# A change to a kernel

A Trainium2 kernel in Tile for eight cores. Each change is traced through the code before it is run; then its result is given, and at the end why.

## The inputs

From the reference program:

~~~python
kernel_name = 'mk_conv_seq_d2_conv_nchw256_cc1be4'
~~~

The reference program's inputs, by name, type and shape, before any split over the cores:

~~~text
x: bfloat16 [32, 256, 32, 32]
L0_conv_Wg: bfloat16 [128, 256]
L0_conv_bg: bfloat16 [128]
L0_conv_Wth: bfloat16 [128, 256]
L0_conv_bth: bfloat16 [128]
L0_conv_Wph: bfloat16 [128, 256]
L0_conv_bph: bfloat16 [128]
L0_conv_Ww: bfloat16 [256, 128]
L0_conv_bw: bfloat16 [256]
L0_conv_gamma: bfloat16 [256]
L0_conv_beta: bfloat16 [256]
L1_conv_weights: bfloat16 [256, 256, 3, 3]
L1_conv_gamma: bfloat16 [256]
L1_conv_beta: bfloat16 [256]
~~~

## The kernel

This version passes the check below.

~~~python
import ml_dtypes
import numpy as np
from concourse import mybir
from concourse.libnrt import (
    PhysicalAddress,
    get_dma_mask_from_physical,
    logical_to_physical_core_id,
)
BF16 = mybir.dt.bfloat16
F16 = mybir.dt.float16
F32 = mybir.dt.float32
AF = mybir.ActivationFunctionType
ALU = mybir.AluOpType
ET = mybir.EngineType
AX = mybir.AxisListType
GROUPS = [list(range(8))]
J = 4
HW = 1024
PW = 34
EPS = 1e-5
O_X = 0
O_U = 16384
O_YP = 28672
O_REC = 36864
O_P = 36864
O_TH = 69632
O_PH = 73728
O_G = 77824
O_YN = 81984
O_SGN = 90112
O_HS = 99328
O_UP = 108544
O_RAW = 117760
O_A = 127232
O_YC = 136576
O_V = 153664
def input_shard_spec():
    return {"x": (("core_a", "core_b", "hbm"), None, None, None)}
def kernel(tc, ins, outs):
    nc = tc.nc
    out = outs[0]
    x_in = ins["x"]
    eye = np.eye(128, dtype=np.float32)
    sel4_np = np.tile(np.eye(4, dtype=np.float32) / 8.0, (8, 1))
    sel2_np = np.tile(np.eye(2, dtype=np.float32) / 8.0, (8, 1))
    ident_d = nc.inline_tensor(eye, name="c_ident")
    identb_d = nc.inline_tensor(eye.astype(ml_dtypes.bfloat16), name="c_identb")
    sel4_d = nc.inline_tensor(sel4_np, name="c_sel4")
    sel2_d = nc.inline_tensor(sel2_np, name="c_sel2")
    with (
        tc.sbuf_pool(name="misc", bufs=1) as misc,
        tc.sbuf_pool(name="main", bufs=1) as main,
    ):
        xt = [main.tile([128, 2, HW], BF16, name=f"x{j}", offset=O_X + j * 4096) for j in range(J)]
        wsm = misc.tile([128, 3, 256], BF16, name="wsm")
        ww = misc.tile([128, 2, 128], BF16, name="ww")
        ident = misc.tile([128, 128], F32, name="ident")
        identb = misc.tile([128, 128], BF16, name="identb")
        identh = misc.tile([128, 128], F16, name="identh")
        sel4 = misc.tile([32, 4], F32, name="sel4")
        sel2 = misc.tile([16, 2], F32, name="sel2")
        vecb = misc.tile([128, 12], BF16, name="vecb")
        vec = misc.tile([128, 12], F32, name="vec")
        raw = [main.tile([128, 2304], BF16, name=f"raw{h}", offset=O_RAW + h * 4608) for h in range(2)]
        def xview(j):
            return x_in[j].rearrange("(k p) h w -> p k (h w)", p=128)
        nc.scalar.dma_start(out=identb[:], in_=identb_d[:, :])
        for i, n in enumerate(("L0_conv_Wth", "L0_conv_Wph", "L0_conv_Wg")):
            nc.scalar.dma_start(out=wsm[:, i, :], in_=ins[n][:, :])
        for k in range(2):
            nc.sync.dma_start(out=xt[0][:, k, :], in_=xview(0)[:, k, :])
        with nc.allow_non_contiguous_dma("small vectors"):
            for c, n in ((0, "L0_conv_bth"), (1, "L0_conv_bph"), (2, "L0_conv_bg")):
                nc.gpsimd.dma_start(out=vecb[:, c : c + 1], in_=ins[n].rearrange("(p o) -> p o", o=1))
        nc.gpsimd.dma_start(out=ident[:], in_=ident_d[:, :])
        nc.scalar.dma_start(out=ww[:], in_=ins["L0_conv_Ww"].rearrange("(k p) c -> p k c", p=128))
        nc.sync.dma_start(out=xt[1][:], in_=xview(1))
        wv = ins["L1_conv_weights"].rearrange("(k p) i a b -> k p (i a b)", p=128)
        for h in range(2):
            nc.sync.dma_start(out=raw[h][:], in_=wv[h])
        nc.sync.dma_start(out=xt[2][:], in_=xview(2))
        nc.sync.dma_start(out=xt[3][:], in_=xview(3))
        with nc.allow_non_contiguous_dma("small vectors"):
            for c, n in (
                (4, "L0_conv_gamma"),
                (6, "L0_conv_beta"),
                (8, "L1_conv_gamma"),
                (10, "L1_conv_beta"),
            ):
                nc.sync.dma_start(out=vecb[:, c : c + 2], in_=ins[n].rearrange("(k p) -> p k", p=128))
            nc.sync.dma_start(out=sel4[:], in_=sel4_d[:, :])
            nc.sync.dma_start(out=sel2[:], in_=sel2_d[:, :])
        nc.vector.tensor_copy(vec[:, 0:3], vecb[:, 0:3])
        nc.vector.tensor_copy(identh[:], identb[:])
        mhalf = misc.tile([128, 2], F32, name="mhalf")
        nc.gpsimd.memset(mhalf[:], -0.5)
        st1 = misc.tile([128, 2, 8, 6], F32, name="st1")
        mv1 = misc.tile([128, 2, 2], F32, name="mv1")
        ms1 = misc.tile([128, 2, 2], F32, name="ms1")
        snd1 = misc.tile([4, 128], F32, name="snd1")
        rcv1 = misc.tile([32, 128], F32, name="rcv1")
        gl1 = misc.tile([128, 4], F32, name="gl1")
        s1 = misc.tile([128, 2], F32, name="s1")
        t1 = misc.tile([128, 2], F32, name="t1")
        tmp1 = misc.tile([128, 4], F32, name="tmp1")
        asum = misc.tile([128, 2], F32, name="asum")
        alpha = misc.tile([128, 2], F32, name="alpha")
        wT = misc.tile([128, 6, 128], BF16, name="wT")
        wwT = misc.tile([128, 2, 128], BF16, name="wwT")
        yc = [main.tile([128, HW], F16, name=f"yc{j}", offset=O_YC + j * 2048) for j in range(J)]
        U = main.tile([128, 2, 12, 256], BF16, name="U", offset=O_U)
        sgn = [main.tile([128, 9, 256], BF16, name=f"sgn{h}", offset=O_SGN + h * 4608) for h in range(2)]
        hs = [main.tile([128, 9, 256], BF16, name=f"hs{h}", offset=O_HS + h * 4608) for h in range(2)]
        up = [main.tile([128, 2, 3, 256], BF16, name=f"up{h}", offset=O_UP + h * 3072) for h in range(2)]
        e02 = main.tile([128, 2, 3, 256], BF16, name="e02", offset=O_UP + 6144)
        def prep_weights(h):
            nc.scalar.activation(
                sgn[h][:].rearrange("p t i -> p i t"), raw[h][:].rearrange("p (i t) -> p i t", t=9), AF.Sign
            )
            nc.vector.tensor_reduce(asum[:, h : h + 1], raw[h][:], AX.X, ALU.add, apply_absolute_value=True)
            nc.vector.tensor_scalar_mul(alpha[:, h : h + 1], asum[:, h : h + 1], 1.0 / 2304.0)
            nc.gpsimd.tensor_scalar_mul(hs[h][:], sgn[h][:], 0.5)
            nc.gpsimd.tensor_tensor(e02[:, h], hs[h][:, 0:3], hs[h][:, 6:9], ALU.add)
            nc.gpsimd.tensor_tensor(up[h][:, 0], e02[:, h], hs[h][:, 3:6], ALU.add)
            nc.gpsimd.tensor_tensor(up[h][:, 1], e02[:, h], hs[h][:, 3:6], ALU.subtract)
        def utrans(ps_tile, h, k, grp, eng):
            pt = ps_tile(BF16, 1024)
            for e in range(6):
                kk, kx = grp * 2 + e // 3, e % 3
                isl = slice(k * 128, (k + 1) * 128)
                if kk == 0:
                    src = sgn[h][:, kx, isl]
                elif kk == 3:
                    src = sgn[h][:, 6 + kx, isl]
                else:
                    src = up[h][:, kk - 1, kx, isl]
                nc.tensor.transpose(pt[:, e * 128 : (e + 1) * 128], src, identb[:])
            dst = U[:, k, grp * 6 : grp * 6 + 6, h * 128 : (h + 1) * 128]
            srcp = pt[:, :768].rearrange("p (e o) -> p e o", o=128)
            if eng == "v":
                nc.vector.tensor_copy(dst, srcp)
            else:
                nc.scalar.copy(dst, srcp)
        with tc.psum_pool(name="psA", bufs=1) as psA:
            def mm(dtype=F32, n=512):
                return psA.tile([128, n], dtype, name="mm", tag="mm", bufs=4)
            pw = mm(BF16, 1024)
            for i in range(3):
                for k in range(2):
                    q = i * 2 + k
                    nc.tensor.transpose(pw[:, q * 128 : (q + 1) * 128], wsm[:, i, k * 128 : (k + 1) * 128], identb[:])
            nc.vector.tensor_copy(wT[:].rearrange("p a b -> p (a b)"), pw[:, :768])
            th, ph, gT, P, yn = {}, {}, {}, {}, {}
            def qkv(j):
                b = j % 2
                th[j] = main.tile([128, HW], F16, name=f"th{j}", offset=O_TH + b * 2048)
                ph[j] = main.tile([128, HW], F16, name=f"ph{j}", offset=O_PH + b * 2048)
                gT[j] = main.tile([128, 8, 129], F16, name=f"g{j}", offset=O_G + b * 2080)
                for n in range(2):
                    for dst, wi, bi in ((ph[j], 1, 1), (th[j], 0, 0)):
                        ps = mm()
                        for k in range(2):
                            nc.tensor.matmul(
                                ps[:], wT[:, wi * 2 + k, :], xt[j][:, k, n * 512 : (n + 1) * 512],
                                start=(k == 0), stop=(k == 1),
                            )
                        dsl = dst[:, n * 512 : (n + 1) * 512]
                        if wi == 0 or j == 0:
                            nc.scalar.activation(dsl, ps[:], AF.Identity, bias=vec[:, bi : bi + 1])
                        else:
                            nc.vector.tensor_scalar_add(dsl, ps[:], vec[:, bi : bi + 1])
                nc.gpsimd.memset(gT[j][:, :, 128:129], 1.0)
                for q in range(2):
                    ps = mm()
                    for t in range(4):
                        m = q * 4 + t
                        for k in range(2):
                            nc.tensor.matmul(
                                ps[:, t * 128 : (t + 1) * 128], xt[j][:, k, m * 128 : (m + 1) * 128], wT[:, 4 + k, :],
                                start=(k == 0), stop=(k == 1),
                            )
                    nc.vector.tensor_copy(
                        gT[j][:, q * 4 : q * 4 + 4, :128], ps[:].rearrange("p (t c) -> p t c", c=128)
                    )
            def ftile(j, m):
                if m == 0:
                    P[j] = main.tile([128, 8, HW], F16, name=f"P{j}", offset=O_P + (j % 2) * 16384)
                ps = psA.tile([128, HW], F32, name="f", tag="f", bufs=2)
                for n in range(2):
                    nc.tensor.matmul(
                        ps[:, n * 512 : (n + 1) * 512], ph[j][:, m * 128 : (m + 1) * 128],
                        th[j][:, n * 512 : (n + 1) * 512], start=True, stop=True,
                    )
                nc.scalar.activation(P[j][:, m, :], ps[:], AF.Exp)
            ypsum = {}
            def ytile(j, t):
                if t == 0:
                    yn[j] = main.tile([128, 8, 128], F16, name=f"yn{j}", offset=O_YN + (j % 2) * 2048)
                if t % 2 == 0:
                    ypsum[j] = mm()
                ps = ypsum[j]
                o = (t % 2) * 129
                for m in range(8):
                    nc.tensor.matmul(
                        ps[:, o : o + 129], P[j][:, m, t * 128 : (t + 1) * 128], gT[j][:, m, :],
                        start=(m == 0), stop=(m == 7),
                    )
                if t % 2 == 1:
                    v = ps[:, :258].rearrange("p (t c) -> p t c", c=129)
                    rs = misc.tile([128, 2, 1], F32, name="rs", tag="rs", bufs=4)
                    nc.vector.reciprocal(rs[:], v[:, :, 128:129])
                    nc.vector.tensor_tensor(
                        yn[j][:, t - 1 : t + 1, :], v[:, :, :128], rs[:].broadcast_to([128, 2, 128]), ALU.mult
                    )
            def wyout(j, n):
                pt = mm(F16, 1024)
                for t in range(4):
                    nc.tensor.transpose(pt[:, t * 128 : (t + 1) * 128], yn[j][:, n * 4 + t, :], identh[:])
                ysl = yc[j][:, n * 512 : (n + 1) * 512]
                nc.vector.tensor_scalar_add(ysl, pt[:, :512], vec[:, 2:3])
                for h in range(2):
                    ps = mm()
                    nc.tensor.matmul(ps[:], wwT[:, h, :], ysl, start=True, stop=True)
                    nc.vector.bn_stats(st1[:, h, j * 2 + n, :], ps[:])
            qkv(0)
            for m in range(8):
                ftile(0, m)
            pw2 = mm(BF16, 1024)
            for k in range(2):
                nc.tensor.transpose(pw2[:, k * 128 : (k + 1) * 128], ww[:, k, :], identb[:])
            nc.vector.tensor_copy(wwT[:].rearrange("p a b -> p (a b)"), pw2[:, :256])
            for j in range(J):
                if j + 1 < J:
                    qkv(j + 1)
                if j < 2:
                    prep_weights(j)
                for t in range(8):
                    if j + 1 < J:
                        ftile(j + 1, t)
                    ytile(j, t)
                    if t == 4:
                        wyout(j, 0)
                    if j == 2 and t % 2 == 1:
                        utrans(mm, 0, t // 4, (t // 2) % 2, "v")
                wyout(j, 1)
            nc.vector.tensor_copy(vec[:, 4:12], vecb[:, 4:12])
            for h in range(2):
                nc.vector.bn_aggr(mv1[:, h, :], st1[:, h, :, :].rearrange("p a b -> p (a b)"))
            nc.vector.tensor_copy(ms1[:, 0, :], mv1[:, :, 0])
            nc.vector.tensor_tensor(tmp1[:, 0:2], mv1[:, :, 0], mv1[:, :, 0], ALU.mult)
            nc.vector.tensor_tensor(ms1[:, 1, :], tmp1[:, 0:2], mv1[:, :, 1], ALU.add)
            pst = mm()
            nc.tensor.transpose(pst[:4, :128], ms1[:].rearrange("p a b -> p (a b)"), ident[:])
            nc.vector.tensor_copy(snd1[:], pst[:4, :128])
            with tc.collective(replica_groups=GROUPS, shared_outs=[rcv1[:]], sems=1) as cc:
                inc = cc.remote_dma_broadcast_einops(
                    rcv1[:], snd1[:], remote_sem=cc.sems[0], repeat="R p f -> S (R p) f"
                )
                cc.wait_inc(cc.sems[0], inc, acquire=[rcv1[:]])
            for q in range(4):
                utrans(mm, 1, q // 2, q % 2, "s")
            psr = mm()
            nc.tensor.matmul(psr[:, :4], rcv1[:], sel4[:], start=True, stop=True)
            nc.vector.tensor_copy(gl1[:], psr[:, :4])
            nc.vector.tensor_tensor(tmp1[:, 0:2], gl1[:, 0:2], gl1[:, 0:2], ALU.mult)
            nc.vector.tensor_tensor(tmp1[:, 2:4], gl1[:, 2:4], tmp1[:, 0:2], ALU.subtract)
            nc.vector.tensor_scalar(tmp1[:, 2:4], tmp1[:, 2:4], 0.0, EPS, ALU.max, ALU.add)
            nc.gpsimd.tensor_tensor(tmp1[:, 2:4], tmp1[:, 2:4], mhalf[:], ALU.pow)
            nc.vector.tensor_tensor(s1[:], tmp1[:, 2:4], vec[:, 4:6], ALU.mult)
            nc.vector.tensor_tensor(tmp1[:, 0:2], gl1[:, 0:2], s1[:], ALU.mult)
            nc.vector.tensor_tensor(t1[:], vec[:, 6:8], tmp1[:, 0:2], ALU.subtract)
        V = {}
        at = {}
        for b in range(2):
            for k in range(2):
                at[b, k] = main.tile([128, PW * PW], BF16, name=f"a{b}{k}", offset=O_A + (b * 2 + k) * 2336)
                nc.gpsimd.memset(at[b, k][:], 0.0)
        rec = main.tile([128, 7, 7, HW], BF16, name="rec", offset=O_REC)
        yp = [main.tile([128, HW], F16, name=f"yp{j}", offset=O_YP + j * 2048) for j in range(J)]
        with tc.psum_pool(name="psB", bufs=1) as psB:
            def bank():
                return psB.tile([128, 512], F32, name="M", tag="M", bufs=6)
            def residual(j):
                V[j] = main.tile([128, 2, 4, 16, PW], BF16, name=f"V{j}", offset=O_V + j * 8704)
                for k in range(2):
                    wz = psB.tile([128, HW], F32, name="wz", tag="wz", bufs=1)
                    for n in range(2):
                        nc.tensor.matmul(
                            wz[:, n * 512 : (n + 1) * 512], wwT[:, k, :], yc[j][:, n * 512 : (n + 1) * 512],
                            start=True, stop=True,
                        )
                    u = main.tile([128, HW], F32, name=f"u{j}{k}", offset=O_P + k * 4096)
                    nc.vector.scalar_tensor_tensor(
                        u[:], wz[:], s1[:, k : k + 1], xt[j][:, k, :], ALU.mult, ALU.add
                    )
                    a = at[j % 2, k][:].rearrange("p (h w) -> p h w", w=PW)
                    nc.scalar.activation(
                        a[:, 1:33, 1:33], u[:].rearrange("p (h w) -> p h w", w=32), AF.Sign, bias=t1[:, k : k + 1]
                    )
                    d = [a[:, i : i + 31 : 2, :] for i in range(4)]
                    e3 = nc.vector if j == 0 else nc.gpsimd
                    nc.vector.tensor_tensor(V[j][:, k, 1], d[1], d[2], ALU.add)
                    nc.vector.tensor_tensor(V[j][:, k, 2], d[2], d[1], ALU.subtract)
                    nc.vector.tensor_tensor(V[j][:, k, 0], d[0], d[2], ALU.subtract)
                    e3.tensor_tensor(V[j][:, k, 3], d[1], d[3], ALU.subtract)
                    nc.scalar.activation(xt[j][:, k, :], u[:], AF.Identity, bias=t1[:, k : k + 1])
            def conv(j, h, st2):
                M = []
                for kk in (1, 2, 0, 3):
                    ps = bank()
                    i = 0
                    for k in range(2):
                        for kx in range(3):
                            nc.tensor.matmul(
                                ps[:], U[:, k, kk * 3 + kx, h * 128 : (h + 1) * 128],
                                V[j][:, k, kk, :, kx : kx + 32], start=(i == 0), stop=(i == 5),
                            )
                            i += 1
                    M.append(ps)
                c1 = misc.tile([128, 512], F32, name="c1", tag="c1", bufs=2)
                ca = misc.tile([128, 512], F32, name="ca", tag="ca", bufs=1)
                nc.scalar.copy(c1[:], M[0][:])
                yv = yp[j][:].rearrange("p (t r w) -> p t r w", r=2, w=32)
                def r16(ap):
                    return ap.rearrange("p (t w) -> p t w", w=32)
                nc.vector.tensor_tensor(ca[:], c1[:], M[1][:], ALU.add)
                nc.vector.tensor_tensor(c1[:], c1[:], M[1][:], ALU.subtract)
                nc.vector.tensor_tensor(yv[:, :, 0, :], r16(ca[:]), r16(M[2][:]), ALU.add)
                nc.vector.tensor_tensor(yv[:, :, 1, :], r16(c1[:]), r16(M[3][:]), ALU.subtract)
                for n in range(2):
                    nc.vector.bn_stats(st2[:, j * 2 + n, :], yp[j][:, n * 512 : (n + 1) * 512])
            for h in range(2):
                st2 = misc.tile([128, 8, 6], F32, name=f"st2{h}")
                if h == 0:
                    residual(0)
                    residual(1)
                for j in range(J):
                    conv(j, h, st2)
                    if h == 0 and j + 2 < J:
                        residual(j + 2)
                mv2 = misc.tile([128, 2], F32, name=f"mv2{h}")
                ms2 = misc.tile([128, 2], F32, name=f"ms2{h}")
                tm2 = misc.tile([128, 4], F32, name=f"tm2{h}")
                snd2 = misc.tile([2, 128], F32, name=f"snd2{h}")
                rcv2 = misc.tile([16, 128], F32, name=f"rcv2{h}")
                gl2 = misc.tile([128, 2], F32, name=f"gl2{h}")
                s2 = misc.tile([128, 1], F32, name=f"s2{h}")
                t2 = misc.tile([128, 1], F32, name=f"t2{h}")
                al = alpha[:, h : h + 1]
                nc.gpsimd.tensor_tensor(tm2[:, 2:3], al, al, ALU.mult)
                nc.gpsimd.tensor_tensor(tm2[:, 3:4], al, vec[:, 8 + h : 9 + h], ALU.mult)
                nc.vector.bn_aggr(mv2[:], st2[:].rearrange("p a b -> p (a b)"))
                nc.vector.tensor_copy(ms2[:, 0:1], mv2[:, 0:1])
                nc.vector.scalar_tensor_tensor(
                    ms2[:, 1:2], mv2[:, 0:1], mv2[:, 0:1], mv2[:, 1:2], ALU.mult, ALU.add
                )
                pst = bank()
                nc.tensor.transpose(pst[:2, :128], ms2[:], ident[:])
                nc.vector.tensor_copy(snd2[:], pst[:2, :128])
                slots = [j if h == 0 else (4 + j if j < 3 else 0) for j in range(J)]
                with tc.collective(
                    replica_groups=GROUPS,
                    shared_outs=[rcv2[:]] + [rec[:, s] for s in slots],
                    sems=1 + 2 * J,
                ) as cc:
                    inc = cc.remote_dma_broadcast_einops(
                        rcv2[:], snd2[:], remote_sem=cc.sems[0], repeat="R p f -> S (R p) f"
                    )
                    cc.wait_inc(cc.sems[0], inc, acquire=[rcv2[:]])
                    psr = bank()
                    nc.tensor.matmul(psr[:, :2], rcv2[:], sel2[:], start=True, stop=True)
                    nc.vector.tensor_copy(gl2[:], psr[:, :2])
                    nc.vector.tensor_tensor(tm2[:, 0:1], gl2[:, 0:1], gl2[:, 0:1], ALU.mult)
                    nc.vector.tensor_tensor(tm2[:, 1:2], gl2[:, 1:2], tm2[:, 0:1], ALU.subtract)
                    nc.vector.tensor_scalar(tm2[:, 1:2], tm2[:, 1:2], 0.0, tm2[:, 2:3], ALU.max, ALU.mult)
                    nc.vector.tensor_scalar_add(tm2[:, 1:2], tm2[:, 1:2], EPS)
                    nc.gpsimd.tensor_tensor(tm2[:, 1:2], tm2[:, 1:2], mhalf[:, 0:1], ALU.pow)
                    nc.vector.tensor_tensor(s2[:], tm2[:, 1:2], tm2[:, 3:4], ALU.mult)
                    nc.vector.tensor_tensor(tm2[:, 0:1], gl2[:, 0:1], s2[:], ALU.mult)
                    nc.vector.tensor_tensor(t2[:], vec[:, 10 + h : 11 + h], tm2[:, 0:1], ALU.subtract)
                    for j in range(J):
                        vb = misc.tile([128, HW], BF16, name="vb", tag="vb", bufs=2)
                        if j % 2 == 0 and h == 1:
                            nc.vector.tensor_scalar(vb[:], yp[j][:], s2[:], t2[:], ALU.mult, ALU.add)
                        else:
                            nc.scalar.activation(vb[:], yp[j][:], AF.Identity, bias=t2[:], scale=s2[:])
                        nc.vector.tensor_tensor(xt[j][:, h, :], vb[:], xt[j][:, h, :], ALU.add)
                    ship(tc, cc, out, xt, rec, slots, h)
def ship(tc, cc, out, xt, rec, slots, h):
    nc = tc.nc
    csl = slice(h * 128, (h + 1) * 128)
    for arm in tc.SwitchCoreId([ET.Pool, ET.SP], n=128):
        r = arm.logical % 8
        base = arm.logical - r
        phys = [logical_to_physical_core_id(base + q, arm.node_id_4) for q in range(8)]
        masks = [None] + [get_dma_mask_from_physical(phys[q], phys[0]) for q in range(1, 8)]
        bits = [0] + [m.bit_count() for m in masks[1:]]
        near = [q for q in range(1, 8) if bits[q] == 16]
        far = [q for q in range(1, 8) if bits[q] != 16]
        if r == 0:
            ov = out.rearrange("(r j) c a b -> j c r (a b)", j=J)
            for j in range(J):
                nc.sync.dma_start(out=ov[j, csl, 0], in_=xt[j][:, h, :])
            for j in range(J):
                for g, ranks in enumerate((near, far)):
                    assert ranks == list(range(ranks[0], ranks[-1] + 1))
                    rsl = slice(ranks[0] - 1, ranks[-1])
                    dst = rec[:, slots[j], rsl]
                    cc.wait_inc(cc.sems[1 + 2 * j + g], sum(bits[q] for q in ranks), acquire=[dst])
                    nc.sync.dma_start(out=ov[j, csl, ranks[0] : ranks[-1] + 1], in_=dst)
        else:
            pa = PhysicalAddress.from_phys(phys[0], node_id=arm.node_id_4)
            for j in range(J):
                cc.remote_dma(
                    rec[:, slots[j], r - 1, :], xt[j][:, h, :],
                    remote_sem=cc.sems[1 + 2 * j + (r in far)], pid=pa.pnc, routing_id=pa.rid,
                    dma_engine_mask=masks[r],
                )
~~~

## The check

Each version is built for the chip and then run in the instruction-level simulator with its race detector on. The run must end, and the outputs must be finite and agree with the reference within bounds. A version can fail by a data race, a semaphore race, a deadlock, NaN or inf, wrong values, a read of memory that it has not written, or a refusal by the build. The simulator fills memory that was never written with NaN and refuses most reads of bytes that still belong to an earlier tile. Tile gives a tile its slot at its first write; tiles of one tag take their slots in the order in which the code first writes them, while other ready work may be reordered; a deadlock over slots is found when the kernel is built. The race detector takes semaphore waits and drains, with what follows from them, as order. Queue order serves between TensorE's matmuls and transposes, except in the row-tile case below; on another engine it does not order a compute instruction's write after an earlier compute instruction's read, whatever the distance. It also counts as data races, when nothing orders them, two engines on one PSUM bank and 32-partition quadrant, reads included; two matmuls from different row tiles of one tiling mode into one bank and quadrant; and two Pool instructions in which different Q7 cores both read or both write the same 16 partitions, the cores being counted from each operand's start partition. A wait on an engine's compute instruction covers its earlier compute instructions. Most reads of SBUF or PSUM bytes last written under another tensor's name are refused, padding included.

## Change 1, to the kernel above

~~~diff
--- before.py
+++ after.py
@@ -1,3 +1,4 @@
+import math
 import ml_dtypes
 import numpy as np
 from concourse import mybir
@@ -18,21 +19,26 @@
 HW = 1024
 PW = 34
 EPS = 1e-5
+G = 4
+DIRECT = 2
+NPIX = 32 * HW
 O_X = 0
 O_U = 16384
 O_YP = 28672
-O_REC = 36864
+O_ZZ = 36864
+O_REC = 53248
 O_P = 36864
 O_TH = 69632
 O_PH = 73728
 O_G = 77824
 O_YN = 81984
+O_YC = 86080
 O_SGN = 90112
 O_HS = 99328
 O_UP = 108544
 O_RAW = 117760
 O_A = 127232
-O_YC = 136576
+O_WY = 136576
 O_V = 153664
 def input_shard_spec():
     return {"x": (("core_a", "core_b", "hbm"), None, None, None)}
@@ -41,12 +47,7 @@
     out = outs[0]
     x_in = ins["x"]
     eye = np.eye(128, dtype=np.float32)
-    sel4_np = np.tile(np.eye(4, dtype=np.float32) / 8.0, (8, 1))
-    sel2_np = np.tile(np.eye(2, dtype=np.float32) / 8.0, (8, 1))
-    ident_d = nc.inline_tensor(eye, name="c_ident")
     identb_d = nc.inline_tensor(eye.astype(ml_dtypes.bfloat16), name="c_identb")
-    sel4_d = nc.inline_tensor(sel4_np, name="c_sel4")
-    sel2_d = nc.inline_tensor(sel2_np, name="c_sel2")
     with (
         tc.sbuf_pool(name="misc", bufs=1) as misc,
         tc.sbuf_pool(name="main", bufs=1) as main,
@@ -54,13 +55,10 @@
         xt = [main.tile([128, 2, HW], BF16, name=f"x{j}", offset=O_X + j * 4096) for j in range(J)]
         wsm = misc.tile([128, 3, 256], BF16, name="wsm")
         ww = misc.tile([128, 2, 128], BF16, name="ww")
-        ident = misc.tile([128, 128], F32, name="ident")
         identb = misc.tile([128, 128], BF16, name="identb")
         identh = misc.tile([128, 128], F16, name="identh")
-        sel4 = misc.tile([32, 4], F32, name="sel4")
-        sel2 = misc.tile([16, 2], F32, name="sel2")
-        vecb = misc.tile([128, 12], BF16, name="vecb")
-        vec = misc.tile([128, 12], F32, name="vec")
+        vecb = misc.tile([128, 16], BF16, name="vecb")
+        vec = misc.tile([128, 16], F32, name="vec")
         raw = [main.tile([128, 2304], BF16, name=f"raw{h}", offset=O_RAW + h * 4608) for h in range(2)]
         def xview(j):
             return x_in[j].rearrange("(k p) h w -> p k (h w)", p=128)
@@ -72,7 +70,6 @@
         with nc.allow_non_contiguous_dma("small vectors"):
             for c, n in ((0, "L0_conv_bth"), (1, "L0_conv_bph"), (2, "L0_conv_bg")):
                 nc.gpsimd.dma_start(out=vecb[:, c : c + 1], in_=ins[n].rearrange("(p o) -> p o", o=1))
-        nc.gpsimd.dma_start(out=ident[:], in_=ident_d[:, :])
         nc.scalar.dma_start(out=ww[:], in_=ins["L0_conv_Ww"].rearrange("(k p) c -> p k c", p=128))
         nc.sync.dma_start(out=xt[1][:], in_=xview(1))
         wv = ins["L1_conv_weights"].rearrange("(k p) i a b -> k p (i a b)", p=128)
@@ -81,33 +78,34 @@
         nc.sync.dma_start(out=xt[2][:], in_=xview(2))
         nc.sync.dma_start(out=xt[3][:], in_=xview(3))
         with nc.allow_non_contiguous_dma("small vectors"):
-            for c, n in (
-                (4, "L0_conv_gamma"),
-                (6, "L0_conv_beta"),
-                (8, "L1_conv_gamma"),
-                (10, "L1_conv_beta"),
-            ):
+            for c, n in ((4, "L0_conv_gamma"), (6, "L0_conv_beta")):
                 nc.sync.dma_start(out=vecb[:, c : c + 2], in_=ins[n].rearrange("(k p) -> p k", p=128))
-            nc.sync.dma_start(out=sel4[:], in_=sel4_d[:, :])
-            nc.sync.dma_start(out=sel2[:], in_=sel2_d[:, :])
+            for c, n in ((8, "L1_conv_gamma"), (12, "L1_conv_beta")):
+                for half in range(2):
+                    nc.sync.dma_start(
+                        out=vecb[half * 64 : half * 64 + 64, c : c + 4], in_=ins[n].rearrange("(g p) -> p g", p=64)
+                    )
         nc.vector.tensor_copy(vec[:, 0:3], vecb[:, 0:3])
         nc.vector.tensor_copy(identh[:], identb[:])
         mhalf = misc.tile([128, 2], F32, name="mhalf")
         nc.gpsimd.memset(mhalf[:], -0.5)
         st1 = misc.tile([128, 2, 8, 6], F32, name="st1")
         mv1 = misc.tile([128, 2, 2], F32, name="mv1")
-        ms1 = misc.tile([128, 2, 2], F32, name="ms1")
-        snd1 = misc.tile([4, 128], F32, name="snd1")
-        rcv1 = misc.tile([32, 128], F32, name="rcv1")
-        gl1 = misc.tile([128, 4], F32, name="gl1")
+        rcv1 = misc.tile([128, 8, 4], F32, name="rcv1")
+        gl1 = misc.tile([128, 2, 2], F32, name="gl1")
         s1 = misc.tile([128, 2], F32, name="s1")
         t1 = misc.tile([128, 2], F32, name="t1")
-        tmp1 = misc.tile([128, 4], F32, name="tmp1")
+        tmp1 = misc.tile([128, 2], F32, name="tmp1")
+        nm1 = misc.tile([128, 2], F32, name="nm1")
         asum = misc.tile([128, 2], F32, name="asum")
-        alpha = misc.tile([128, 2], F32, name="alpha")
+        asg = misc.tile([128, 4], F32, name="asg")
+        en = misc.tile([128, 4], F32, name="en")
+        acc = misc.tile([128, G, 12], F32, name="acc")
+        nc.gpsimd.memset(acc[:], 0.0)
+        W1 = misc.tile([128, 2, 3, 64], BF16, name="W1")
         wT = misc.tile([128, 6, 128], BF16, name="wT")
         wwT = misc.tile([128, 2, 128], BF16, name="wwT")
-        yc = [main.tile([128, HW], F16, name=f"yc{j}", offset=O_YC + j * 2048) for j in range(J)]
+        wy = [main.tile([128, 2, HW], F16, name=f"wy{j}", offset=O_WY + j * 4096) for j in range(J)]
         U = main.tile([128, 2, 12, 256], BF16, name="U", offset=O_U)
         sgn = [main.tile([128, 9, 256], BF16, name=f"sgn{h}", offset=O_SGN + h * 4608) for h in range(2)]
         hs = [main.tile([128, 9, 256], BF16, name=f"hs{h}", offset=O_HS + h * 4608) for h in range(2)]
@@ -118,7 +116,6 @@
                 sgn[h][:].rearrange("p t i -> p i t"), raw[h][:].rearrange("p (i t) -> p i t", t=9), AF.Sign
             )
             nc.vector.tensor_reduce(asum[:, h : h + 1], raw[h][:], AX.X, ALU.add, apply_absolute_value=True)
-            nc.vector.tensor_scalar_mul(alpha[:, h : h + 1], asum[:, h : h + 1], 1.0 / 2304.0)
             nc.gpsimd.tensor_scalar_mul(hs[h][:], sgn[h][:], 0.5)
             nc.gpsimd.tensor_tensor(e02[:, h], hs[h][:, 0:3], hs[h][:, 6:9], ALU.add)
             nc.gpsimd.tensor_tensor(up[h][:, 0], e02[:, h], hs[h][:, 3:6], ALU.add)
@@ -141,6 +138,15 @@
                 nc.vector.tensor_copy(dst, srcp)
             else:
                 nc.scalar.copy(dst, srcp)
+        def w1trans(ps_tile):
+            pt = ps_tile(BF16, 1024)
+            for k in range(2):
+                for kx in range(3):
+                    e = k * 3 + kx
+                    nc.tensor.transpose(
+                        pt[:, e * 64 : e * 64 + 64], sgn[0][0:64, 3 + kx, k * 128 : (k + 1) * 128], identb[0:64, 0:64]
+                    )
+            nc.vector.tensor_copy(W1[:].rearrange("p a b c -> p (a b c)"), pt[:, :384])
         with tc.psum_pool(name="psA", bufs=1) as psA:
             def mm(dtype=F32, n=512):
                 return psA.tile([128, n], dtype, name="mm", tag="mm", bufs=4)
@@ -216,12 +222,14 @@
                 pt = mm(F16, 1024)
                 for t in range(4):
                     nc.tensor.transpose(pt[:, t * 128 : (t + 1) * 128], yn[j][:, n * 4 + t, :], identh[:])
-                ysl = yc[j][:, n * 512 : (n + 1) * 512]
+                yc = main.tile([128, 512], F16, name=f"yc{j}{n}", offset=O_YC + (j * 2 + n) % 4 * 1024)
+                ysl = yc[:]
                 nc.vector.tensor_scalar_add(ysl, pt[:, :512], vec[:, 2:3])
                 for h in range(2):
                     ps = mm()
                     nc.tensor.matmul(ps[:], wwT[:, h, :], ysl, start=True, stop=True)
                     nc.vector.bn_stats(st1[:, h, j * 2 + n, :], ps[:])
+                    nc.scalar.copy(wy[j][:, h, n * 512 : (n + 1) * 512], ps[:])
             qkv(0)
             for m in range(8):
                 ftile(0, m)
@@ -242,153 +250,213 @@
                         wyout(j, 0)
                     if j == 2 and t % 2 == 1:
                         utrans(mm, 0, t // 4, (t // 2) % 2, "v")
+                    if j == 2 and t == 6:
+                        w1trans(mm)
                 wyout(j, 1)
-            nc.vector.tensor_copy(vec[:, 4:12], vecb[:, 4:12])
+            nc.vector.tensor_copy(vec[:, 4:16], vecb[:, 4:16])
+            nc.vector.tensor_scalar_mul(vec[:, 4:6], vec[:, 4:6], math.sqrt(8.0))
+            nc.vector.tensor_scalar_mul(vec[:, 8:12], vec[:, 8:12], math.sqrt(NPIX))
             for h in range(2):
                 nc.vector.bn_aggr(mv1[:, h, :], st1[:, h, :, :].rearrange("p a b -> p (a b)"))
-            nc.vector.tensor_copy(ms1[:, 0, :], mv1[:, :, 0])
-            nc.vector.tensor_tensor(tmp1[:, 0:2], mv1[:, :, 0], mv1[:, :, 0], ALU.mult)
-            nc.vector.tensor_tensor(ms1[:, 1, :], tmp1[:, 0:2], mv1[:, :, 1], ALU.add)
-            pst = mm()
-            nc.tensor.transpose(pst[:4, :128], ms1[:].rearrange("p a b -> p (a b)"), ident[:])
-            nc.vector.tensor_copy(snd1[:], pst[:4, :128])
+            nc.vector.tensor_tensor(tmp1[:], mv1[:, :, 0], mv1[:, :, 0], ALU.mult)
+            nc.vector.tensor_tensor(mv1[:, :, 1], tmp1[:], mv1[:, :, 1], ALU.add)
             with tc.collective(replica_groups=GROUPS, shared_outs=[rcv1[:]], sems=1) as cc:
                 inc = cc.remote_dma_broadcast_einops(
-                    rcv1[:], snd1[:], remote_sem=cc.sems[0], repeat="R p f -> S (R p) f"
+                    rcv1[:], mv1[:].rearrange("p a b -> p (a b)"), remote_sem=cc.sems[0], repeat="R p f -> S p R f"
                 )
                 cc.wait_inc(cc.sems[0], inc, acquire=[rcv1[:]])
             for q in range(4):
                 utrans(mm, 1, q // 2, q % 2, "s")
-            psr = mm()
-            nc.tensor.matmul(psr[:, :4], rcv1[:], sel4[:], start=True, stop=True)
-            nc.vector.tensor_copy(gl1[:], psr[:, :4])
-            nc.vector.tensor_tensor(tmp1[:, 0:2], gl1[:, 0:2], gl1[:, 0:2], ALU.mult)
-            nc.vector.tensor_tensor(tmp1[:, 2:4], gl1[:, 2:4], tmp1[:, 0:2], ALU.subtract)
-            nc.vector.tensor_scalar(tmp1[:, 2:4], tmp1[:, 2:4], 0.0, EPS, ALU.max, ALU.add)
-            nc.gpsimd.tensor_tensor(tmp1[:, 2:4], tmp1[:, 2:4], mhalf[:], ALU.pow)
-            nc.vector.tensor_tensor(s1[:], tmp1[:, 2:4], vec[:, 4:6], ALU.mult)
-            nc.vector.tensor_tensor(tmp1[:, 0:2], gl1[:, 0:2], s1[:], ALU.mult)
-            nc.vector.tensor_tensor(t1[:], vec[:, 6:8], tmp1[:, 0:2], ALU.subtract)
+            with nc.allow_non_contiguous_dma("small vectors"):
+                for half in range(2):
+                    for q in range(2):
+                        nc.sync.dma_start(
+                            out=asg[half * 64 : half * 64 + 64, q::2], in_=asum[q * 64 : q * 64 + 64, :]
+                        )
+            nc.gpsimd.tensor_scalar_mul(asg[:], asg[:], 1.0 / (2304.0 * math.sqrt(EPS * NPIX)))
+            nc.gpsimd.tensor_tensor(asg[:], asg[:], asg[:], ALU.mult)
+            nc.vector.tensor_reduce(
+                gl1[:].rearrange("p a b -> p (a b)"), rcv1[:].rearrange("p r f -> p f r"), AX.X, ALU.add
+            )
+            nc.vector.tensor_scalar_mul(nm1[:], gl1[:, :, 0], -0.125)
+            nc.vector.tensor_tensor(tmp1[:], nm1[:], gl1[:, :, 0], ALU.mult)
+            nc.vector.tensor_tensor(tmp1[:], tmp1[:], gl1[:, :, 1], ALU.add)
+            nc.vector.tensor_scalar(tmp1[:], tmp1[:], 0.0, 8.0 * EPS, ALU.max, ALU.add)
+            nc.gpsimd.tensor_tensor(tmp1[:], tmp1[:], mhalf[:], ALU.pow)
+            nc.vector.tensor_tensor(s1[:], tmp1[:], vec[:, 4:6], ALU.mult)
+            nc.vector.tensor_tensor(t1[:], nm1[:], s1[:], ALU.mult)
+            nc.vector.tensor_tensor(t1[:], t1[:], vec[:, 6:8], ALU.add)
         V = {}
         at = {}
         for b in range(2):
             for k in range(2):
                 at[b, k] = main.tile([128, PW * PW], BF16, name=f"a{b}{k}", offset=O_A + (b * 2 + k) * 2336)
                 nc.gpsimd.memset(at[b, k][:], 0.0)
-        rec = main.tile([128, 7, 7, HW], BF16, name="rec", offset=O_REC)
-        yp = [main.tile([128, HW], F16, name=f"yp{j}", offset=O_YP + j * 2048) for j in range(J)]
+        rec = main.tile([128, 12, 7, 512], BF16, name="rec", offset=O_REC)
+        zz = [main.tile([128, G, 512], BF16, name=f"zz{j}", offset=O_ZZ + j * 4096) for j in range(J)]
         with tc.psum_pool(name="psB", bufs=1) as psB:
             def bank():
-                return psB.tile([128, 512], F32, name="M", tag="M", bufs=6)
-            def residual(j):
-                V[j] = main.tile([128, 2, 4, 16, PW], BF16, name=f"V{j}", offset=O_V + j * 8704)
+                return psB.tile([128, 512], F32, name="M", tag="M", bufs=8)
+            def aview(j, k):
+                return at[j % 2, k][:].rearrange("p (h w) -> p h w", w=PW)
+            def residual(j, k):
+                vt = misc.tile([128, HW], F16, name="vt", tag="vt", bufs=2)
+                nc.vector.tensor_scalar(vt[:], wy[j][:, k, :], s1[:, k : k + 1], t1[:, k : k + 1], ALU.mult, ALU.add)
+                z = xt[j][:, k, :]
+                nc.vector.tensor_tensor(z, vt[:], z, ALU.add)
+                nc.scalar.activation(aview(j, k)[:, 1:33, 1:33], z.rearrange("p (h w) -> p h w", w=32), AF.Sign)
+                for half in range(2):
+                    for q in range(2):
+                        nc.sync.dma_start(
+                            out=zz[j][half * 64 : half * 64 + 64, k * 2 + q, :],
+                            in_=xt[j][q * 64 : q * 64 + 64, k, half * 512 : half * 512 + 512],
+                        )
+            def wino_in(j, k):
+                if k == 0:
+                    V[j] = main.tile([128, 2, 4, 16, PW], BF16, name=f"V{j}", offset=O_V + j * 8704)
+                a = aview(j, k)
+                d = [a[:, i : i + 31 : 2, :] for i in range(4)]
+                nc.vector.tensor_tensor(V[j][:, k, 1], d[1], d[2], ALU.add)
+                nc.vector.tensor_tensor(V[j][:, k, 2], d[2], d[1], ALU.subtract)
+                nc.vector.tensor_tensor(V[j][:, k, 0], d[0], d[2], ALU.subtract)
+                nc.gpsimd.tensor_tensor(V[j][:, k, 3], d[1], d[3], ALU.subtract)
+            def ypt(g, j):
+                return main.tile([128, 512], F16, name=f"yp{g}{j}", offset=O_YP + (g % 2) * 4096 + j * 1024)
+            yp = {}
+            def conv_direct(g, j):
+                assert g == 0
+                ps = bank()
+                i = 0
                 for k in range(2):
-                    wz = psB.tile([128, HW], F32, name="wz", tag="wz", bufs=1)
-                    for n in range(2):
-                        nc.tensor.matmul(
-                            wz[:, n * 512 : (n + 1) * 512], wwT[:, k, :], yc[j][:, n * 512 : (n + 1) * 512],
-                            start=True, stop=True,
-                        )
-                    u = main.tile([128, HW], F32, name=f"u{j}{k}", offset=O_P + k * 4096)
-                    nc.vector.scalar_tensor_tensor(
-                        u[:], wz[:], s1[:, k : k + 1], xt[j][:, k, :], ALU.mult, ALU.add
-                    )
-                    a = at[j % 2, k][:].rearrange("p (h w) -> p h w", w=PW)
-                    nc.scalar.activation(
-                        a[:, 1:33, 1:33], u[:].rearrange("p (h w) -> p h w", w=32), AF.Sign, bias=t1[:, k : k + 1]
-                    )
-                    d = [a[:, i : i + 31 : 2, :] for i in range(4)]
-                    e3 = nc.vector if j == 0 else nc.gpsimd
-                    nc.vector.tensor_tensor(V[j][:, k, 1], d[1], d[2], ALU.add)
-                    nc.vector.tensor_tensor(V[j][:, k, 2], d[2], d[1], ALU.subtract)
-                    nc.vector.tensor_tensor(V[j][:, k, 0], d[0], d[2], ALU.subtract)
-                    e3.tensor_tensor(V[j][:, k, 3], d[1], d[3], ALU.subtract)
-                    nc.scalar.activation(xt[j][:, k, :], u[:], AF.Identity, bias=t1[:, k : k + 1])
-            def conv(j, h, st2):
-                M = []
-                for kk in (1, 2, 0, 3):
+                    a = aview(j, k)
+                    for ky in range(3):
+                        for kx in range(3):
+                            w = W1[:, k, kx, :] if ky == 1 else U[:, k, (9 if ky else 0) + kx, 0:64]
+                            for half in range(2):
+                                nc.tensor.matmul(
+                                    ps[half * 64 : half * 64 + 64, :], w,
+                                    a[:, half * 16 + ky : half * 16 + ky + 16, kx : kx + 32],
+                                    start=(i == 0), stop=(i == 17), tile_position=(0, 64 * half),
+                                )
+                            i += 1
+                y = yp[g, j] = ypt(g, j)
+                nc.scalar.activation(y[:], ps[:], AF.Copy, accum_out=acc[:, g, 2 * j : 2 * j + 1])
+                sq = misc.tile([128, 512], F16, name="sq", tag="sq", bufs=1)
+                nc.scalar.activation(sq[:], ps[:], AF.Square, accum_out=acc[:, g, 8 + j : 9 + j])
+            def conv(g, j):
+                M = {}
+                for pair in ((1, 2), (0, 3)):
                     ps = bank()
-                    i = 0
-                    for k in range(2):
-                        for kx in range(3):
-                            nc.tensor.matmul(
-                                ps[:], U[:, k, kk * 3 + kx, h * 128 : (h + 1) * 128],
-                                V[j][:, k, kk, :, kx : kx + 32], start=(i == 0), stop=(i == 5),
-                            )
-                            i += 1
-                    M.append(ps)
-                c1 = misc.tile([128, 512], F32, name="c1", tag="c1", bufs=2)
-                ca = misc.tile([128, 512], F32, name="ca", tag="ca", bufs=1)
-                nc.scalar.copy(c1[:], M[0][:])
-                yv = yp[j][:].rearrange("p (t r w) -> p t r w", r=2, w=32)
-                def r16(ap):
+                    for o, kk in enumerate(pair):
+                        M[kk] = ps[:, o * 256 : o * 256 + 256]
+                        i = 0
+                        for k in range(2):
+                            for kx in range(3):
+                                for half in range(2):
+                                    nc.tensor.matmul(
+                                        ps[half * 64 : half * 64 + 64, o * 256 : o * 256 + 256],
+                                        U[:, k, kk * 3 + kx, g * 64 : g * 64 + 64],
+                                        V[j][:, k, kk, half * 8 : half * 8 + 8, kx : kx + 32],
+                                        start=(i == 0), stop=(i == 5), tile_position=(0, 64 * half),
+                                    )
+                                i += 1
+                c1 = misc.tile([128, 256], F32, name="c1", tag="c1", bufs=2)
+                ca = misc.tile([128, 256], F32, name="ca", tag="ca", bufs=1)
+                nc.scalar.copy(c1[:], M[1])
+                y = yp[g, j] = ypt(g, j)
+                yv = y[:].rearrange("p (t r w) -> p t r w", r=2, w=32)
+                def r8(ap):
                     return ap.rearrange("p (t w) -> p t w", w=32)
-                nc.vector.tensor_tensor(ca[:], c1[:], M[1][:], ALU.add)
-                nc.vector.tensor_tensor(c1[:], c1[:], M[1][:], ALU.subtract)
-                nc.vector.tensor_tensor(yv[:, :, 0, :], r16(ca[:]), r16(M[2][:]), ALU.add)
-                nc.vector.tensor_tensor(yv[:, :, 1, :], r16(c1[:]), r16(M[3][:]), ALU.subtract)
-                for n in range(2):
-                    nc.vector.bn_stats(st2[:, j * 2 + n, :], yp[j][:, n * 512 : (n + 1) * 512])
-            for h in range(2):
-                st2 = misc.tile([128, 8, 6], F32, name=f"st2{h}")
-                if h == 0:
-                    residual(0)
-                    residual(1)
-                for j in range(J):
-                    conv(j, h, st2)
-                    if h == 0 and j + 2 < J:
-                        residual(j + 2)
-                mv2 = misc.tile([128, 2], F32, name=f"mv2{h}")
-                ms2 = misc.tile([128, 2], F32, name=f"ms2{h}")
-                tm2 = misc.tile([128, 4], F32, name=f"tm2{h}")
-                snd2 = misc.tile([2, 128], F32, name=f"snd2{h}")
-                rcv2 = misc.tile([16, 128], F32, name=f"rcv2{h}")
-                gl2 = misc.tile([128, 2], F32, name=f"gl2{h}")
-                s2 = misc.tile([128, 1], F32, name=f"s2{h}")
-                t2 = misc.tile([128, 1], F32, name=f"t2{h}")
-                al = alpha[:, h : h + 1]
-                nc.gpsimd.tensor_tensor(tm2[:, 2:3], al, al, ALU.mult)
-                nc.gpsimd.tensor_tensor(tm2[:, 3:4], al, vec[:, 8 + h : 9 + h], ALU.mult)
-                nc.vector.bn_aggr(mv2[:], st2[:].rearrange("p a b -> p (a b)"))
-                nc.vector.tensor_copy(ms2[:, 0:1], mv2[:, 0:1])
+                nc.vector.tensor_tensor(ca[:], c1[:], M[2], ALU.add)
+                nc.vector.tensor_tensor(c1[:], c1[:], M[2], ALU.subtract)
                 nc.vector.scalar_tensor_tensor(
-                    ms2[:, 1:2], mv2[:, 0:1], mv2[:, 0:1], mv2[:, 1:2], ALU.mult, ALU.add
+                    yv[:, :, 0, :], r8(ca[:]), 0.0, r8(M[0]), ALU.add, ALU.add,
+                    accum_out=acc[:, g, 2 * j : 2 * j + 1],
                 )
-                pst = bank()
-                nc.tensor.transpose(pst[:2, :128], ms2[:], ident[:])
-                nc.vector.tensor_copy(snd2[:], pst[:2, :128])
-                slots = [j if h == 0 else (4 + j if j < 3 else 0) for j in range(J)]
+                nc.vector.scalar_tensor_tensor(
+                    yv[:, :, 1, :], r8(c1[:]), 0.0, r8(M[3]), ALU.add, ALU.subtract,
+                    accum_out=acc[:, g, 2 * j + 1 : 2 * j + 2],
+                )
+                sq = misc.tile([128, 512], F16, name="sq", tag="sq", bufs=1)
+                nc.scalar.activation(sq[:], y[:], AF.Square, accum_out=acc[:, g, 8 + j : 9 + j])
+            def unit(g, j):
+                if g == 0 and j < DIRECT:
+                    conv_direct(g, j)
+                else:
+                    conv(g, j)
+            residual(0, 0)
+            residual(0, 1)
+            unit(0, 0)
+            nc.vector.reciprocal(en[:], asg[:])
+            residual(1, 0)
+            residual(1, 1)
+            unit(0, 1)
+            wino_in(0, 0)
+            wino_in(0, 1)
+            residual(2, 0)
+            residual(2, 1)
+            wino_in(2, 0)
+            wino_in(2, 1)
+            wino_in(1, 0)
+            wino_in(1, 1)
+            residual(3, 0)
+            residual(3, 1)
+            unit(0, 2)
+            wino_in(3, 0)
+            wino_in(3, 1)
+            unit(0, 3)
+            for g in range(G):
+                rcv2 = misc.tile([128, 2, 8, 12], F32, name=f"rcv2{g}")
+                gl2 = misc.tile([128, 2], F32, name=f"gl2{g}")
+                tm2 = misc.tile([128, 2], F32, name=f"tm2{g}")
+                s2 = misc.tile([128, 1], F32, name=f"s2{g}")
+                t2 = misc.tile([128, 1], F32, name=f"t2{g}")
+                slots = [(g * 4 + j) % 12 for j in range(J)]
                 with tc.collective(
                     replica_groups=GROUPS,
                     shared_outs=[rcv2[:]] + [rec[:, s] for s in slots],
                     sems=1 + 2 * J,
                 ) as cc:
-                    inc = cc.remote_dma_broadcast_einops(
-                        rcv2[:], snd2[:], remote_sem=cc.sems[0], repeat="R p f -> S (R p) f"
-                    )
+                    inc = 0
+                    for dst in range(2):
+                        for src in range(2):
+                            inc += cc.remote_dma_broadcast_einops(
+                                rcv2[dst * 64 : dst * 64 + 64, src], acc[src * 64 : src * 64 + 64, g, :],
+                                remote_sem=cc.sems[0], repeat="R p f -> S p R f",
+                            )
                     cc.wait_inc(cc.sems[0], inc, acquire=[rcv2[:]])
-                    psr = bank()
-                    nc.tensor.matmul(psr[:, :2], rcv2[:], sel2[:], start=True, stop=True)
-                    nc.vector.tensor_copy(gl2[:], psr[:, :2])
-                    nc.vector.tensor_tensor(tm2[:, 0:1], gl2[:, 0:1], gl2[:, 0:1], ALU.mult)
-                    nc.vector.tensor_tensor(tm2[:, 1:2], gl2[:, 1:2], tm2[:, 0:1], ALU.subtract)
-                    nc.vector.tensor_scalar(tm2[:, 1:2], tm2[:, 1:2], 0.0, tm2[:, 2:3], ALU.max, ALU.mult)
-                    nc.vector.tensor_scalar_add(tm2[:, 1:2], tm2[:, 1:2], EPS)
+                    if g + 1 < G:
+                        unit(g + 1, 0)
+                    nc.vector.tensor_reduce(
+                        gl2[:, 0:1], rcv2[:, :, :, 0:8].rearrange("p a r f -> p (a r) f"), AX.XY, ALU.add
+                    )
+                    nc.vector.tensor_reduce(
+                        gl2[:, 1:2], rcv2[:, :, :, 8:12].rearrange("p a r f -> p (a r) f"), AX.XY, ALU.add
+                    )
+                    nc.vector.tensor_scalar_mul(tm2[:, 0:1], gl2[:, 0:1], -1.0 / NPIX)
+                    nc.vector.scalar_tensor_tensor(
+                        tm2[:, 1:2], tm2[:, 0:1], gl2[:, 0:1], gl2[:, 1:2], ALU.mult, ALU.add
+                    )
+                    nc.vector.tensor_scalar(tm2[:, 1:2], tm2[:, 1:2], 0.0, en[:, g : g + 1], ALU.max, ALU.add)
                     nc.gpsimd.tensor_tensor(tm2[:, 1:2], tm2[:, 1:2], mhalf[:, 0:1], ALU.pow)
-                    nc.vector.tensor_tensor(s2[:], tm2[:, 1:2], tm2[:, 3:4], ALU.mult)
-                    nc.vector.tensor_tensor(tm2[:, 0:1], gl2[:, 0:1], s2[:], ALU.mult)
-                    nc.vector.tensor_tensor(t2[:], vec[:, 10 + h : 11 + h], tm2[:, 0:1], ALU.subtract)
+                    nc.vector.tensor_tensor(s2[:], tm2[:, 1:2], vec[:, 8 + g : 9 + g], ALU.mult)
+                    nc.vector.scalar_tensor_tensor(
+                        t2[:], tm2[:, 0:1], s2[:], vec[:, 12 + g : 13 + g], ALU.mult, ALU.add
+                    )
                     for j in range(J):
-                        vb = misc.tile([128, HW], BF16, name="vb", tag="vb", bufs=2)
-                        if j % 2 == 0 and h == 1:
-                            nc.vector.tensor_scalar(vb[:], yp[j][:], s2[:], t2[:], ALU.mult, ALU.add)
+                        vb = misc.tile([128, 512], BF16, name="vb", tag="vb", bufs=2)
+                        if j % 2 == 0:
+                            nc.vector.tensor_scalar(vb[:], yp[g, j][:], s2[:], t2[:], ALU.mult, ALU.add)
                         else:
-                            nc.scalar.activation(vb[:], yp[j][:], AF.Identity, bias=t2[:], scale=s2[:])
-                        nc.vector.tensor_tensor(xt[j][:, h, :], vb[:], xt[j][:, h, :], ALU.add)
-                    ship(tc, cc, out, xt, rec, slots, h)
-def ship(tc, cc, out, xt, rec, slots, h):
+                            nc.scalar.activation(vb[:], yp[g, j][:], AF.Identity, bias=t2[:], scale=s2[:])
+                        nc.vector.tensor_tensor(zz[j][:, g, :], vb[:], zz[j][:, g, :], ALU.add)
+                    ship(tc, cc, out, zz, rec, slots, g)
+                if g + 1 < G:
+                    for j in range(1, J):
+                        unit(g + 1, j)
+def ship(tc, cc, out, zz, rec, slots, g):
     nc = tc.nc
-    csl = slice(h * 128, (h + 1) * 128)
+    csl = slice(g * 64, (g + 1) * 64)
     for arm in tc.SwitchCoreId([ET.Pool, ET.SP], n=128):
         r = arm.logical % 8
         base = arm.logical - r
@@ -400,19 +468,26 @@
         if r == 0:
             ov = out.rearrange("(r j) c a b -> j c r (a b)", j=J)
             for j in range(J):
-                nc.sync.dma_start(out=ov[j, csl, 0], in_=xt[j][:, h, :])
+                for half in range(2):
+                    nc.sync.dma_start(
+                        out=ov[j, csl, 0, half * 512 : half * 512 + 512], in_=zz[j][half * 64 : half * 64 + 64, g, :]
+                    )
             for j in range(J):
-                for g, ranks in enumerate((near, far)):
+                for q, ranks in enumerate((near, far)):
                     assert ranks == list(range(ranks[0], ranks[-1] + 1))
                     rsl = slice(ranks[0] - 1, ranks[-1])
                     dst = rec[:, slots[j], rsl]
-                    cc.wait_inc(cc.sems[1 + 2 * j + g], sum(bits[q] for q in ranks), acquire=[dst])
-                    nc.sync.dma_start(out=ov[j, csl, ranks[0] : ranks[-1] + 1], in_=dst)
+                    cc.wait_inc(cc.sems[1 + 2 * j + q], sum(bits[a] for a in ranks), acquire=[dst])
+                    for half in range(2):
+                        nc.sync.dma_start(
+                            out=ov[j, csl, ranks[0] : ranks[-1] + 1, half * 512 : half * 512 + 512],
+                            in_=rec[half * 64 : half * 64 + 64, slots[j], rsl],
+                        )
         else:
             pa = PhysicalAddress.from_phys(phys[0], node_id=arm.node_id_4)
             for j in range(J):
                 cc.remote_dma(
-                    rec[:, slots[j], r - 1, :], xt[j][:, h, :],
+                    rec[:, slots[j], r - 1, :], zz[j][:, g, :],
                     remote_sem=cc.sems[1 + 2 * j + (r in far)], pid=pa.pnc, routing_id=pa.rid,
                     dma_engine_mask=masks[r],
                 )
~~~

### Trace

1. The diff, hunk by hunk.
 - Constants: `O_ZZ = 36864`, `O_REC = 53248`, `O_YC = 86080`, `O_WY = 136576`; `G`, `DIRECT`, `NPIX` are new.
 - Loads: `ident`, `sel4` and `sel2` go; `vecb`/`vec` grow to 16 columns, and conv gamma/beta land as four 64-channel groups on both partition halves.
 - Statistics tiles: `rcv1` becomes [128, 8, 4]; `asg`, `en`, `acc`, `nm1`, `W1` are new; `wy[j]` holds the Ww product.
 - `w1trans` fills `W1` from `sgn[0]`, using one `mm` tile.
 - `wyout` makes a small `yc` tile per (j, n) at `O_YC + (j * 2 + n) % 4 * 1024` and copies the product into `wy`.
 - First collective: the broadcast keeps partitions and sums eight ranks on VectorE.
 - psB: `residual`, `wino_in`, `conv_direct`, `conv`, `unit`; tag `M` gets 8 buffers and `wz` goes.
 - Second part: four collectives with 9 semaphores each, `rec` [128, 12, 7, 512], `rcv2` [128, 2, 8, 12].
 - `ship`: 64-channel slices, two halves per output DMA.

2. Regions at fixed offsets, bytes per partition.
 - U: 2·12·256·2 = 12288, so 16384 to 28672. yp: 2·4096 from 28672 to 36864.
 - zz: 4·4096 from 36864 to 53248. rec: 12·7·512·2 = 86016, 53248 to 139264.
 - yn: two of 2048, 81984 to 86080.
 - yc: [128, 512] F16 is 1024 bytes; four positions from 86080 end at 86080 + 4096 = 90176.
 - sgn[0]: 9·256·2 = 4608 from `O_SGN = 90112`.
 - wy: 4·4096 from 136576 to 152960, below `O_V = 153664`.
 The gap between yn and sgn is 90112 − 86080 = 4032 bytes, 64 short of four yc tiles. Position 3 covers 89152 to 90176 and shares 90112 to 90176 with sgn[0].

3. Which trips use position 3? (j, n) = (0,0) gives 0, (0,1) gives 1, (1,0) gives 2, (1,1) gives 3; (2,0) to (3,1) repeat 0 to 3. So `yc11` and `yc31` overlap sgn[0].

4. Is sgn[0] alive when `yc11` is written? `prep_weights(0)` runs at j = 0 and writes all of sgn[0]. Its reads are `hs`'s multiply at j = 0, then `utrans(mm, 0, ...)` at j = 2, t = 1, 3, 5, 7, and `w1trans(mm)` at j = 2, t = 6. `utrans` with grp 0, k 0, kx 0 reads `sgn[h][:, 0, 0:128]`, which includes the 32 elements in the shared 64 bytes. `wyout(1, 1)` comes at the end of j = 1, between the write and these reads. The lifetimes conflict in code order.

5. What does Tile do with it? `yc11` can take its bytes only once sgn[0] is released, and the release depends on all accessors of sgn[0], including the j = 2 transposes. Those write `mm` tiles. In `wyout(1, 1)`, after `pt`, the two `ps = mm()` tiles are first written by matmuls whose moving operand is `ysl`, that is `yc11`. First writes of one tag follow code order, so the j = 2 `utrans` tile must come after those `ps` tiles. The cycle is: `yc11` write, release of sgn[0], `utrans` transposes, a later `mm` tile, `wyout(1,1)`'s `ps`, `yc11` write. Four `mm` buffers do not open it, since the order within the tag is the block.

6. Could sgn[0]'s write come after `yc11` and so avoid it? The Sign activation needs only `raw[0]`, loaded early, and stands a whole j ahead of `wyout(1, 1)`. If the write were delayed that far, the order would be unusual; code order gives sgn[0] the bytes first. If placement by offset did not wait at all, the j = 2 transpose would read bytes last written as `yc11`, so no pass follows either way.

7. Does `rec` overlap live data similarly? It covers `at` (127232 to 136576) and part of wy[0]. Its first write belongs to the g = 0 collective, after `residual(3, 1)` and `unit(0, 3)`, the last readers of wy and at. Later units read U and V, both outside it. Code order agrees with the releases there.

8. PSUM in `conv`: two accumulations share one bank, columns 0 to 255 and 256 to 511. The second group's start comes after the first group's i = 5 matmuls, and the Trainium skill's PSUM page says a start clears bits, not data, over its bank and quadrants. The two halves write partitions 0–63 and 64–127, separate quadrants, with row tile 0 in both; these are column tiles, not row tiles. `bufs=8` times one bank fills the eight banks after psA closes.

9. Arithmetic. `acc` is zeroed, so the odd sum columns that `conv_direct` skips add zero. `en` = (2304·√(EPS·NPIX)/asum)² = EPS·NPIX/alpha², matching gamma·√NPIX/√(M2 + en). First norm: s1 = √8·gamma/√(8·var + 8·EPS), consistent. `gl2` sums two source halves, eight ranks, all columns, giving 32·1024 pixels = NPIX. Wait counts in `rcv2` add four broadcasts into `inc`. Rec slots: g = 3 reuses 0 to 3. Each `rec[:, s]` stands in `shared_outs`.

10. Misc space: `vt` 4096, `sq` 1024, `W1` 768 and larger `rcv2` come in; `vb`, `c1`, `ca` lose 5120, and `ident`, `snd1` and the like go. Growth is about 1 KiB, small.

11. Weighing. The one certain fault is the 64-byte overlap of yc position 3 with sgn[0], met at `wyout(1, 1)` against the j = 2 weight transposes. Under slot release it becomes a cycle through tag `mm`, found when the kernel is built and so ahead of anything at run time. Wrong values are the lesser alternative. The forecast is a deadlock.

Verdict before the run: it deadlocks (chance of passing: 5 in 100).

### Result

The version deadlocked.

~~~text
concourse.bass_interp.DeadlockException: Deadlock detected!
Tile yc11_623 (needed by I-624, InstTensorScalarPtr from kernel.py::227) is waiting for a slot of tag 'offset=89152 bytes=1024 bufs=1 align_bytes=32' of pool 'main' (bufs=1); live tiles on the bytes of that tag's free slots: sgn0_158.
If tiles on the same bytes must be live at the same time, give one of them other bytes, for example with offset= or a larger ring window.
Core 0, ins I-626, InstMatmult from kernel.py::230 deadlocked waiting for instruction I-624, InstTensorScalarPtr from kernel.py::227 to complete in instruction I-626
Core 0, ins I-627, InstBNStats from kernel.py::231 deadlocked waiting for instruction I-626, InstMatmult from kernel.py::230 to complete in instruction I-627
Core 0, ins I-628, InstTensorCopy from kernel.py::232 deadlocked waiting for instruction I-627, InstBNStats from kernel.py::231 to complete in instruction I-628
Core 0, ins I-630, InstMatmult from kernel.py::230 deadlocked waiting for instruction I-624, InstTensorScalarPtr from kernel.py::227 to complete in instruction I-630
Core 0, ins I-630, InstMatmult from kernel.py::230 deadlocked waiting for instruction I-626, InstMatmult from kernel.py::230 to start in instruction I-630
Core 0, ins I-631, InstBNStats from kernel.py::231 deadlocked waiting for instruction I-630, InstMatmult from kernel.py::230 to complete in instruction I-631
Core 0, ins I-632, InstTensorCopy from kernel.py::232 deadlocked waiting for instruction I-631, InstBNStats from kernel.py::231 to complete in instruction I-632
Core 0, ins I-632, InstTensorCopy from kernel.py::232 deadlocked waiting for instruction I-626, InstMatmult from kernel.py::230 to start in instruction I-632
Core 0, ins I-637, InstMatmult from kernel.py::169 deadlocked waiting for instruction I-630, InstMatmult from /o
~~~

## Trying a fix

Steps 2 to 5 found it. Tile `yc11_623`, written by I-624 at `offset=89152 bytes=1024`, reaches byte 90176 while `sgn0_158` is live from 90112. The `mm` order closes the cycle. The repair here keeps every `yc` tile below `O_SGN`; three positions end at 89152.

~~~diff
--- before.py
+++ after.py
@@ -223,5 +223,5 @@
                 for t in range(4):
                     nc.tensor.transpose(pt[:, t * 128 : (t + 1) * 128], yn[j][:, n * 4 + t, :], identh[:])
-                yc = main.tile([128, 512], F16, name=f"yc{j}{n}", offset=O_YC + (j * 2 + n) % 4 * 1024)
+                yc = main.tile([128, 512], F16, name=f"yc{j}{n}", offset=O_YC + (j * 2 + n) % 3 * 1024)
                 ysl = yc[:]
                 nc.vector.tensor_scalar_add(ysl, pt[:, :512], vec[:, 2:3])
~~~

With three positions `yc` ends at 89152, 960 bytes below `sgn[0]`, so `yc11` waits only for the matmuls on `yc00`, which precede it in the code. No space is added. The reuse distance shrinks from four tiles to three, which needs no later `mm` tile. The remaining risk is the second part, hidden so far: the column-tiled accumulations, the `accum_out` sums and the four collectives with reused `rec` slots. Chance of passing: 72 in 100.

The patched version passed the check.

The check passes, so the patch cures the fault for the check; the patched version was not run on a chip. It gives up the fourth `yc` position, so a tile now waits for the last use of the one three earlier. Raising `O_SGN`, `O_HS`, `O_UP` and `O_RAW` by 64 bytes each would likely keep four positions, since `raw` would end at 127040, below `O_A = 127232`; no run tested that.

## Why change 1 failed

The deciding rule is the stated Tile rule: tiles of one tag are first written in code order, and bytes pass on only when the earlier tile is released. The missing 64 bytes matter because the readers that would release `sgn[0]` stand behind `yc11` in the order of tag `mm`.

The printed message shows `yc11` waiting for its slot and the two Ww matmuls waiting for `yc11`. That the transposes wait in turn is likely, from the code.

Before the change, `O_YC = 136576` with four 2048-byte tiles ended at 144768, away from `sgn`.

On a chip. The build stops while the instructions are being ordered, so no program exists and nothing reaches a chip.

The trace in hindsight. The forecast was right. Steps 2 to 5 decided it, and the message confirms the pair of tiles. The pass of the patched version, which changes only the number of positions, bears it out.

Step 7 is false in "`residual(3, 1)` and `unit(0, 3)`, the last readers of wy and at": `unit(0, 3)` goes to `conv`, which reads U and V. The last reader of `at` is `wino_in(3, 1)`, still ahead of the collective.

Step 10 is false in "Growth is about 1 KiB": the misc tiles added and removed net to about 0.2 KiB before padding.

The step 6 alternative did not arise: the build waits for the slot. Step 9's reuse of `rec` slots: the patched version keeps that code and passes.

To carry over. When a change places rotating tiles at fixed offsets, add up count times size against the next live region's offset, and check whether the neighbour's last uses depend on the overlapping write, directly or, as here, through tiles of a tag that come after it in code order.
